# A change to a kernel

A Trainium2 kernel in raw Bass. Each change is traced through the code before it is run; then its result is given, and at the end why.

## The inputs

The reference program's inputs, by name, type and shape:

~~~text
x: float32 [8, 256, 1024]
itok_B_0_2: int32 [8]
itok_B_0_23: int32 [8]
L0_cond_W: float32 [1024, 1024]
L0_cond_lora_A: float32 [5, 1024, 32]
L0_cond_lora_B_w: float32 [1024, 32]
L1_cond_W: float32 [1024, 1024]
L1_cond_b: float32 [1024]
L1_cond_lora_As: float32 [32, 1024, 16]
L1_cond_lora_Bs: float32 [32, 16, 1024]
~~~

## The kernel

This version passes the check below.

~~~python
from contextlib import ExitStack
import concourse.bass as bass
from concourse import mybir
F32 = mybir.dt.float32
F32R = mybir.dt.float32r
I32 = mybir.dt.int32
ALU = mybir.AluOpType
COPY = mybir.ActivationFunctionType.Copy
P = 128
LORA0_SCALE = 16 / 32
LORA1_SCALE = 32 / 16
def two_layer_lora_kernel(nc, x, label0, slot1, w0, a0, b0w, w1, bias, a1, b1, out):
    B, S, D = x.shape
    NL, _, R0 = a0.shape
    NS, _, R1 = a1.shape
    KT = D // P
    ST = S // P
    CH = S
    PAIRS = D // CH
    G1 = B * R1
    NC = D + G1
    BLK = NC // 3
    H = D // 2
    UB = 48
    ONE = UB
    assert (S, D, R0, R1, B) == (256, 1024, 32, 16, 8)
    base = (nc.sbuf_base + 31) // 32 * 32
    HK = KT // 2
    V_HI, V_LO = 0, KT * NC * 4
    R_HI, R_LO = 2 * KT * NC * 4, 3 * KT * NC * 4
    LHS_HI = 4 * KT * NC * 4
    SLOT = KT * CH * 4
    LHS_LO = LHS_HI + 2 * SLOT
    RAW = LHS_LO + 2 * SLOT
    B0_ST = RAW + 2 * SLOT
    B0_RAW = B0_ST + KT * P * 4
    EYE = B0_RAW + KT * R0 * 4
    V_SUM = EYE + P * 4
    P_HI = V_SUM + 3 * BLK * 4
    P_LO = P_HI + D * 4
    Y = P_LO + D * 4
    SMALL = Y + 4 * H * 4
    OP = HK * H * 4
    def at(name, shape, dt, offset):
        size = 4
        for n in shape[1:]:
            size *= n
        assert base + offset + size <= nc.sbuf_usable_end
        return nc.alloc_sbuf_tensor_at(name, shape, dt, offset=base + offset)
    v_hi = at("v_hi", [P, KT, NC], F32R, V_HI)
    v_lo = at("v_lo", [P, KT, NC], F32R, V_LO)
    eye = at("eye", [P, P], F32, EYE)
    index = at("index", [1, 2 * B], I32, SMALL)
    index_f = at("index_f", [1, 2 * B], F32, SMALL + 64)
    index_wrap = at("index_wrap", [1, 2 * B], F32, SMALL + 128)
    index_ok = at("index_ok", [1, 2 * B], I32, SMALL + 192)
    b0a1 = at("b0a1", [R0, R1], F32, SMALL + 256)
    b0a1_all = at("b0a1_all", [R0, G1], F32, SMALL + 320)
    w1_raw = at("w1_raw", [P, KT, KT, P], F32, V_LO)
    a1_raw = at("a1_raw", [P, KT, B, R1], F32, V_LO + KT * D * 4)
    r_hi = at("r_hi", [P, KT, NC], F32R, R_HI)
    r_lo = at("r_lo", [P, KT, NC], F32R, R_LO)
    lhs_hi = at("lhs_hi", [P, 2, KT, CH], F32R, LHS_HI)
    lhs_lo = at("lhs_lo", [P, 2, KT, CH], F32R, LHS_LO)
    raw = at("raw", [P, 2, KT * CH], F32, RAW)
    b0_st = at("b0_st", [P, KT, P], F32R, B0_ST)
    b0_raw = at("b0_raw", [P, KT, R0], F32, B0_RAW)
    v_sum = at("v_sum", [P, 3, BLK], F32, V_SUM)
    t1_sum = at("t1_sum", [P, HK, H], F32, Y)
    t2_sum = at("t2_sum", [P, HK, H], F32, RAW + SLOT)
    t4_sum = at("t4_sum", [P, HK, H], F32, LHS_LO + SLOT)
    t3_sum = [at("t3_sum0", [P, 2, H], F32, P_HI),
              at("t3_sum1", [P, 2, H], F32, LHS_HI + SLOT)]
    t_hi = at("t_hi", [P, 4, HK, H], F32R, R_HI)
    t_lo = at("t_lo", [P, 4, HK, H], F32R, R_HI + 4 * OP)
    xt = at("xt", [P, 4, HK, P], F32, R_HI + 8 * OP)
    q = at("q", [R0, NC], F32, R_HI + 3 * OP)
    q_part = at("q_part", [R0, NC], F32, R_HI + 7 * OP)
    s_hi = at("s_hi", [P, 4, HK, P], F32R, LHS_HI + SLOT)
    s_lo = at("s_lo", [P, 4, HK, P], F32R, LHS_LO + SLOT)
    s_sum = at("s_sum", [P, 4, HK, P], F32, RAW + SLOT)
    ac = at("ac", [P, KT, P], F32R, B0_ST)
    a0_raw = at("a0_raw", [P, KT, R0], F32, B0_RAW)
    u_st = at("u_st", [P, S], F32R, V_SUM)
    u_sum = at("u_sum", [64, S], F32, V_SUM + S * 4)
    u_part = at("u_part", [64, S], F32, V_SUM + 2 * S * 4)
    p_hi = at("p_hi", [P, D], F32R, P_HI)
    p_lo = at("p_lo", [64, D], F32R, P_LO)
    b1_raw = at("b1_raw", [P, D], F32, P_LO)
    y = at("y", [P, 4, H], F32, Y)
    m1_sum = at("m1_sum", [P, H], F32, V_HI + 0 * NC * 4 + H * 4)
    u2_sum = at("u2_sum", [P, H], F32, V_HI + 1 * NC * 4 + H * 4)
    z_sum = at("z_sum", [P, H], F32, V_HI + 2 * NC * 4 + H * 4)
    with ExitStack() as ctx:
        bank = [ctx.enter_context(nc.psum_tensor(f"bank{n}", [P, 512], F32)) for n in range(8)]
        def sem(name):
            return ctx.enter_context(nc.semaphore(name))
        index_in = sem("index_in")
        b0_in = sem("b0_in")
        w1_in = [sem(f"w1_in{k}") for k in range(KT)]
        w0_in = [sem(f"w0_in{g}") for g in range(4)]
        a1_in = sem("a1_in")
        raw_in = [sem(f"raw_in{s}") for s in range(2)]
        bias_in = sem("bias_in")
        a0_in = sem("a0_in")
        b1_in = sem("b1_in")
        y_out = [sem(f"y_out{n}") for n in range(4)]
        index_steps = sem("index_steps")
        eye_steps = sem("eye_steps")
        b0_zero = sem("b0_zero")
        b0_hi_made = sem("b0_hi_made")
        b0_lo_made = sem("b0_lo_made")
        w1_eyed = sem("w1_eyed")
        w1_turned = sem("w1_turned")
        r_hi_made = sem("r_hi_made")
        r_lo_made = sem("r_lo_made")
        w0_hi_made = sem("w0_hi_made")
        w0_lo_made = sem("w0_lo_made")
        v_done = sem("v_done")
        v_sum1 = sem("v_sum1")
        v_sum2 = sem("v_sum2")
        v_hi_made = sem("v_hi_made")
        v_lo_made = sem("v_lo_made")
        q_done = sem("q_done")
        q_part_made = sem("q_part_made")
        q_made = sem("q_made")
        b0a1_all_made = sem("b0a1_all_made")
        t1_steps = sem("t1_steps")
        t2_steps = sem("t2_steps")
        t3_steps = sem("t3_steps")
        t4_steps = sem("t4_steps")
        t_hi_made = [sem(f"t{j + 1}_hi_made") for j in range(4)]
        t_lo_made = [sem(f"t{j + 1}_lo_made") for j in range(4)]
        x_turned = sem("x_turned")
        xt_made = sem("xt_made")
        a_hi_made = [sem(f"a_hi_made{g}") for g in range(4)]
        a_lo_made = [sem(f"a_lo_made{g}") for g in range(4)]
        s_sum_made = sem("s_sum_made")
        s_hi_made = [sem(f"s_hi_made{j}") for j in range(4)]
        s_lo_made = [sem(f"s_lo_made{j}") for j in range(4)]
        b1_zeroed = sem("b1_zeroed")
        ac_zeroed = sem("ac_zeroed")
        u_zeroed = sem("u_zeroed")
        ac_a0h_made = sem("ac_a0h_made")
        ac_a0l_made = sem("ac_a0l_made")
        ac_c_made = sem("ac_c_made")
        p_q_made = sem("p_q_made")
        p_ql_made = sem("p_ql_made")
        b1_hi_made = sem("b1_hi_made")
        b1_lo_made = sem("b1_lo_made")
        u_done = sem("u_done")
        u_part_made = sem("u_part_made")
        u_sum_made = sem("u_sum_made")
        corr_done = sem("corr_done")
        h_made = sem("h_made")
        u_hi_made = sem("u_hi_made")
        u_lo_made = sem("u_lo_made")
        m1_done = sem("m1_done")
        m6_done = sem("m6_done")
        m5_done = sem("m5_done")
        m7_done = sem("m7_done")
        m1_made = sem("m1_made")
        u2_made = sem("u2_made")
        z_made = sem("z_made")
        z2_made = sem("z2_made")
        c_done = [sem(f"c_done{n}") for n in range(4)]
        c_made = [sem(f"c_made{n}") for n in range(4)]
        block = ctx.enter_context(nc.Block())
        V_ORDER = [(0, 0), (0, 1), (1, 0), (1, 1), (0, 2), (1, 2)]
        V_BANK = {(e, c): bank[3 * e + c] for e, c in V_ORDER}
        Q_BANK = [bank[3], bank[4], bank[2]]
        BANK_A, BANK_B, BANK_C, BANK_D, BANK_E, U_BANK = bank[:6]
        TURN_BANK = [bank[6], bank[7]]
        V_ALL = 6 * PAIRS
        C11, C12, C21, C22 = range(4)
        def quarter(t, g):
            return t[:, 0, HK * (g % 2):HK * (g % 2) + HK, P * (g // 2):P * (g // 2) + P]
        def v_part(t, r, c, kk):
            k = HK * r + 2 * kk
            return t[:, k:k + 2, H * c:H * c + H]
        @block.sync
        def _(sp):
            sp.dma_start(index[0:1, 0:B], label0.rearrange("(o b) -> o b", o=1)).then_inc(index_in, 16)
            sp.dma_start(index[0:1, B:2 * B], slot1.rearrange("(o b) -> o b", o=1)).then_inc(index_in, 16)
            w1_v = w1.rearrange("(t p) k -> p t k", p=P)
            w0_v = w0.rearrange("(t p) i -> p t i", p=P)
            raw_w0 = raw[:, :, :].rearrange("p s (t i) -> p s t i", t=KT)
            for k in range(KT):
                sp.dma_start(w1_raw[:, k, :, :], w1_v[:, :, P * k:P * k + P]).then_inc(w1_in[k], 16)
                if k % 2 == 0:
                    sp.dma_start(raw_w0[:, 0, k:k + 2, :], w0_v[:, k:k + 2, 0:CH]).then_inc(w0_in[k // 2], 16)
            sp.dma_start(raw_w0[:, 1, :, :], w0_v[:, :, CH:2 * CH]).then_inc(raw_in[1], 16)
            sp.wait_ge(index_steps, 4)
            for b in range(B):
                which = sp.value_load(index_ok[0:1, B + b:B + b + 1], min_val=0, max_val=NS - 1)
                src = a1[bass.DynSlice(which, 1), :, :].rearrange("o (t p) r -> p (o t) r", p=P)
                sp.dma_start(a1_raw[:, :, b, :], src).then_inc(a1_in, 16)
            sp.dma_start(b0_raw[:, :, :], b0w.rearrange("(t p) r -> p t r", p=P)).then_inc(b0_in, 16)
            for c in range(2, PAIRS):
                sp.wait_ge(w0_lo_made, 4 * (c - 1))
                sp.dma_start(raw_w0[:, c % 2, :, :], w0_v[:, :, CH * c:CH * c + CH]).then_inc(raw_in[c % 2], 16)
            def load_x(b):
                src = x[bass.DynSlice(b, 1), :, :].rearrange("o (t p) i -> p (o t) i", p=P)
                sp.dma_start(raw[:, 0, :].rearrange("p (t i) -> p t i", t=ST), src).then_inc(raw_in[0], 16)
            def load_a0(b):
                lab = sp.value_load(index_ok[0:1, bass.DynSlice(b, 1)], min_val=0, max_val=NL - 1)
                src = a0[bass.DynSlice(lab, 1), :, :].rearrange("o (t p) r -> p (o t) r", p=P)
                sp.dma_start(a0_raw[:, :, :], src).then_inc(a0_in, 16)
            def load_b1(b):
                which = sp.value_load(index_ok[0:1, bass.DynSlice(b + B, 1)], min_val=0, max_val=NS - 1)
                src = b1[bass.DynSlice(which, 1), :, :].rearrange("o r n -> (o r) n")
                sp.dma_start(b1_raw[96:96 + R1, :], src).then_inc(b1_in, 16)
            sp.wait_ge(b0_lo_made, 1)
            load_a0(0)
            sp.wait_ge(b1_zeroed, 1)
            sp.dma_start(b1_raw[96 + R1:97 + R1, :], bias.rearrange("(o n) -> o n", o=1)).then_inc(bias_in, 16)
            load_b1(0)
            sp.wait_ge(w0_lo_made, 12)
            load_x(0)
            sp.wait_ge(x_turned, 4)
            load_x(1)
            def store(b, n):
                sp.wait_ge(c_made[n], b + 1)
                dst = out[bass.DynSlice(b, 1), P * (n // 2):P * (n // 2) + P, H * (n % 2):H * (n % 2) + H]
                sp.dma_start(dst.rearrange("o p n -> (o p) n"), y[:, n, :]).then_inc(y_out[n], 16)
            def next_adapters(b):
                sp.wait_ge(ac_a0l_made, b + 1)
                load_a0(b + 1)
                sp.wait_ge(b1_lo_made, b + 1)
                load_b1(b + 1)
            def next_x(b):
                sp.wait_ge(x_turned, 4 * b + 8)
                load_x(b + 2)
            def batch(b):
                next_adapters(b)
                next_x(b)
                for n in (C11, C22, C12, C21):
                    store(b, n)
            next_adapters(0)
            next_x(0)
            for n in range(4):
                store(0, n)
            with sp.Fori(1, B - 2) as b:
                batch(b)
            next_adapters(B - 2)
            for n in (C11, C22, C12, C21):
                store(B - 2, n)
            for n in (C11, C22, C12, C21):
                store(B - 1, n)
            for n in range(4):
                sp.wait_ge(y_out[n], 16 * B)
        @block.gpsimd
        def _(pool):
            nc.gpsimd.memset(eye[:, :], 0.0).then_inc(eye_steps, 1)
            pool.wait_ge(eye_steps, 1)
            nc.gpsimd.affine_select(out=eye[:, :], in_=eye[:, :], compare_op=ALU.not_equal, fill=1.0, base=0,
                                    pattern=[[-1, P]], channel_multiplier=1).then_inc(eye_steps, 1)
            pool.wait_ge(eye_steps, 2)
            for k in range(KT):
                pool.wait_ge(w1_in[k], 16)
                nc.gpsimd.tensor_tensor(w1_raw[:, k, k, :], w1_raw[:, k, k, :], eye[:, :],
                                        ALU.add).then_inc(w1_eyed, 1)
                if k == 0:
                    nc.gpsimd.memset(b0_st[:, :, :].bitcast(F32), 0.0).then_inc(b0_zero, 1)
            pool.wait_ge(w1_eyed, KT)
            nc.gpsimd.memset(b1_raw[96:128, :], 0.0).then_inc(b1_zeroed, 1)
            pool.wait_ge(b1_zeroed, 1)
            def difference(step, total, new, old, kk, made):
                if step:
                    pool.wait_ge(made, 3 * kk + step)
                one, part, op = ((v_part(v_hi, *new, kk).bitcast(F32), v_part(v_hi, *old, kk), ALU.subtract),
                                 (total, v_part(v_lo, *old, kk), ALU.subtract),
                                 (total, v_part(v_lo, *new, kk), ALU.add))[step]
                nc.gpsimd.tensor_tensor(total, one, part.bitcast(F32), op).then_inc(made, 1)
            def t1_step(n):
                kk, step = divmod(n, 3)
                pool.wait_ge(v_lo_made, 12)
                difference(step, t1_sum[:, 2 * kk:2 * kk + 2, :], (0, 1), (0, 0), kk, t1_steps)
            def t3_step(n):
                kk, step = divmod(n, 3)
                pool.wait_ge(v_lo_made, 18 + 6 * kk)
                difference(step, t3_sum[kk][:, :, :], (1, 1), (0, 1), kk, t3_steps)
            for n in range(V_ALL):
                e, c = V_ORDER[n % 6]
                it = 2 * (n // 6) + e
                pool.wait_ge(v_sum1, n + 1)
                nc.gpsimd.tensor_tensor(v_sum[:, n % 3, :], v_sum[:, n % 3, :],
                                        r_lo[:, it, BLK * c:BLK * c + BLK].bitcast(F32),
                                        ALU.add).then_inc(v_sum2, 1)
                if 12 <= n < 18:
                    t1_step(n - 12)
                if 18 <= n < 21:
                    t3_step(n - 18)
            def adapter_columns(b):
                cols = bass.DynSlice(b * R1 + D, R1)
                nc.gpsimd.tensor_copy(ac[:, :, R0:UB], v_hi[:, :, cols].bitcast(F32)).then_inc(ac_c_made, 1)
                nc.gpsimd.tensor_copy(ac[:, :, 64 + R0:64 + UB], v_lo[:, :, cols].bitcast(F32)).then_inc(ac_c_made, 1)
            def b0a1_columns(b):
                nc.gpsimd.tensor_copy(b0a1[:, :], b0a1_all[:, bass.DynSlice(b * R1, R1)]).then_inc(ac_c_made, 1)
            def sums(b):
                def total(j, one, other, op):
                    nc.gpsimd.tensor_tensor(s_sum[:, j, :, :], one, other, op).then_inc(s_sum_made, 1)
                pool.wait_ge(xt_made, 4 * b)
                total(0, xt[:, 2, :, :], xt[:, 3, :, :], ALU.add)
                pool.wait_ge(s_sum_made, 4 * b - 3)
                total(1, s_sum[:, 0, :, :], xt[:, 0, :, :], ALU.subtract)
                total(2, xt[:, 0, :, :], xt[:, 2, :, :], ALU.subtract)
                pool.wait_ge(s_sum_made, 4 * b - 2)
                total(3, xt[:, 1, :, :], s_sum[:, 1, :, :], ALU.subtract)
            pool.wait_ge(v_done, V_ALL)
            for n in range(3, 6):
                t3_step(n)
            pool.wait_ge(q_done, 3)
            nc.gpsimd.memset(ac[:, :, :].bitcast(F32), 0.0).then_inc(ac_zeroed, 1)
            pool.wait_ge(v_lo_made, V_ALL)
            pool.wait_ge(ac_zeroed, 1)
            adapter_columns(0)
            pool.wait_ge(ac_c_made, 2)
            nc.gpsimd.memset(u_st[32:64, :].bitcast(F32), 1.0).then_inc(u_zeroed, 1)
            pool.wait_ge(u_zeroed, 1)
            nc.gpsimd.memset(u_st[96:128, :].bitcast(F32), 0.0).then_inc(u_zeroed, 1)
            pool.wait_ge(u_zeroed, 2)
            pool.wait_ge(q_made, 3)
            nc.gpsimd.tensor_copy(b0a1_all[:, :], q[:, D:NC]).then_inc(b0a1_all_made, 1)
            pool.wait_ge(b0a1_all_made, 1)
            b0a1_columns(0)
            pool.wait_ge(u_done, 1)
            adapter_columns(1)
            pool.wait_ge(corr_done, 1)
            b0a1_columns(1)
            pool.wait_ge(t_lo_made[1], 2)
            sums(1)
            def batch(b):
                pool.wait_ge(u_done, b + 1)
                adapter_columns(b + 1)
                pool.wait_ge(corr_done, b + 1)
                b0a1_columns(b + 1)
                for j in range(4):
                    pool.wait_ge(s_lo_made[j], b)
                sums(b + 1)
            with pool.Fori(1, B - 1) as b:
                batch(b)
        @block.scalar
        def _(act):
            def copy(out_ap, in_ap, made, scale=1.0):
                nc.scalar.activation(out_ap, in_ap, COPY, scale=scale).then_inc(made, 1)
            def w0_hi(c, g):
                cols = slice(2 * CH * g, 2 * CH * g + 2 * CH)
                copy(lhs_hi[:, c % 2, 2 * g:2 * g + 2, :].rearrange("p t i -> p (t i)"), raw[:, c % 2, cols],
                     w0_hi_made)
            for k in range(KT):
                for h in range(2):
                    act.wait_ge(w1_turned, 2 * k + h + 1)
                    copy(r_hi[:, k, H * h:H * h + H], TURN_BANK[h][:, :], r_hi_made)
                if k % 2 == 0:
                    act.wait_ge(w0_in[k // 2], 16)
                    w0_hi(0, k // 2)
            act.wait_ge(a1_in, 16 * B)
            copy(r_hi[:, :, D:NC], a1_raw[:, :, :, :].rearrange("p t b r -> p t (b r)"), r_hi_made, LORA1_SCALE)
            act.wait_ge(b0_in, 16)
            act.wait_ge(b0_zero, 1)
            copy(b0_st[:, :, 0:R0], b0_raw[:, :, :], b0_hi_made)
            act.wait_ge(raw_in[1], 16)
            for g in range(4):
                w0_hi(1, g)
            for n in range(V_ALL):
                e, c = V_ORDER[n % 6]
                it = 2 * (n // 6) + e
                act.wait_ge(v_sum2, n + 1)
                copy(v_hi[:, it, BLK * c:BLK * c + BLK], v_sum[:, n % 3, :], v_hi_made)
                if n % 6 == 5 and n // 6 + 2 < PAIRS:
                    pair = n // 6 + 2
                    act.wait_ge(raw_in[pair % 2], 16 * (1 + pair % 2))
                    for g in range(4):
                        w0_hi(pair, g)
                if n == 6 * 3 - 1:
                    for g in range(4):
                        act.wait_ge(x_turned, g + 1)
                        copy(quarter(lhs_hi, g), TURN_BANK[g % 2][:, :].rearrange("p (t s) -> p t s", t=HK),
                             a_hi_made[g])
            def t_high(j, kk, total):
                copy(t_hi[:, j, 2 * kk:2 * kk + 2, :], total, t_hi_made[j])
            def a0_high(b):
                act.wait_ge(a0_in, 16 * b + 16)
                copy(ac[:, :, 0:R0], a0_raw[:, :, :], ac_a0h_made)
            def b1_high(b):
                act.wait_ge(b1_in, 16 * b + 16)
                copy(p_hi[32:64, :], b1_raw[96:128, :], b1_hi_made)
                copy(p_hi[96:128, :], b1_raw[96:128, :], b1_hi_made)
            def turned(b, g):
                act.wait_ge(x_turned, 4 * b + g + 1)
                copy(xt[:, g, :, :], TURN_BANK[g % 2][:, :].rearrange("p (t s) -> p t s", t=HK), xt_made)
            def a_high(b, g):
                act.wait_ge(xt_made, 4 * b - 3 + g)
                copy(quarter(lhs_hi, g), xt[:, g, :, :], a_hi_made[g])
            def s_high(b, j):
                act.wait_ge(s_sum_made, 4 * b - 3 + j)
                copy(s_hi[:, j, :, :], s_sum[:, j, :, :], s_hi_made[j])
            act.wait_ge(q_done, 3)
            for c in range(3):
                copy(q_part[:, BLK * c:BLK * c + BLK], Q_BANK[c][64:96, 0:BLK], q_part_made, LORA0_SCALE)
            act.wait_ge(ac_zeroed, 1)
            a0_high(0)
            act.wait_ge(t3_steps, 3)
            t_high(2, 0, t3_sum[0][:, :, :])
            act.wait_ge(t1_steps, 6)
            for kk in range(2):
                t_high(0, kk, t1_sum[:, 2 * kk:2 * kk + 2, :])
            act.wait_ge(q_made, 3)
            act.wait_ge(t_lo_made[2], 1)
            copy(p_hi[0:R0, :], q[:, 0:D], p_q_made)
            copy(p_hi[64:64 + R0, :], q[:, 0:D], p_q_made)
            act.wait_ge(bias_in, 16)
            b1_high(0)
            act.wait_ge(t2_steps, 4)
            for kk in range(2):
                t_high(1, kk, t2_sum[:, 2 * kk:2 * kk + 2, :])
            act.wait_ge(u_done, 1)
            copy(u_part[:, :], U_BANK[64:128, 0:S], u_part_made)
            for g in range(2):
                turned(1, g)
            for g in range(2):
                a_high(1, g)
            act.wait_ge(h_made, 1)
            copy(u_st[0:UB, :], u_sum[0:UB, :], u_hi_made)
            a0_high(1)
            act.wait_ge(t3_steps, 6)
            t_high(2, 1, t3_sum[1][:, :, :])
            for g in range(2, 4):
                turned(1, g)
            act.wait_ge(p_ql_made, 1)
            act.wait_ge(b0a1_all_made, 1)
            act.wait_ge(t4_steps, 4)
            for kk in range(2):
                t_high(3, kk, t4_sum[:, 2 * kk:2 * kk + 2, :])
            act.wait_ge(c_done[C11], 1)
            act.wait_ge(t_lo_made[0], 2)
            act.wait_ge(t2_steps, 4)
            copy(y[:, C11, :], BANK_A[:, :], c_made[C11])
            act.wait_ge(t_lo_made[2], 2)
            act.wait_ge(t_lo_made[3], 2)
            for j in (1, 0, 2, 3):
                s_high(1, j)
            act.wait_ge(c_done[C21], 1)
            copy(y[:, C21, :], BANK_C[:, :], c_made[C21])
            act.wait_ge(c_done[C22], 1)
            a_high(1, 2)
            def batch(b, final):
                act.wait_ge(c_done[C21], b)
                act.wait_ge(c_done[C22], b)
                a_high(b, 3)
                b1_high(b)
                act.wait_ge(m1_done, b)
                act.wait_ge(c_made[C12], b)
                copy(m1_sum[:, :], BANK_A[:, :], m1_made)
                if not final:
                    act.wait_ge(a_lo_made[3], b + 1)
                    act.wait_ge(s_sum_made, 4 * b)
                    for g in range(2):
                        turned(b + 1, g)
                act.wait_ge(u_done, b + 1)
                act.wait_ge(u_sum_made, b)
                copy(u_part[:, :], U_BANK[64:128, 0:S], u_part_made)
                if not final:
                    a_high(b + 1, 0)
                    a0_high(b + 1)
                    for g in range(2, 4):
                        turned(b + 1, g)
                    a_high(b + 1, 2)
                act.wait_ge(h_made, b + 1)
                copy(u_st[0:UB, :], u_sum[0:UB, :], u_hi_made)
                if not final:
                    act.wait_ge(m5_done, b)
                    s_high(b + 1, 0)
                act.wait_ge(c_done[C11], b + 1)
                act.wait_ge(y_out[C11], 16 * b)
                copy(y[:, C11, :], BANK_A[:, :], c_made[C11])
                if not final:
                    a_high(b + 1, 1)
                    act.wait_ge(m6_done, b)
                    s_high(b + 1, 1)
                    act.wait_ge(m7_done, b)
                    s_high(b + 1, 2)
                    act.wait_ge(c_done[C12], b + 1)
                    s_high(b + 1, 3)
            with act.Fori(1, B - 1) as b:
                batch(b, False)
            batch(B - 1, True)
        @block.vector
        def _(dve):
            def tt(out_ap, one, other, op, made):
                nc.vector.tensor_tensor(out_ap, one, other, op).then_inc(made, 1)
            dve.wait_ge(index_in, 32)
            nc.vector.tensor_copy(index_f[:, :], index[:, :]).then_inc(index_steps, 1)
            dve.wait_ge(index_steps, 1)
            for n, (lo, hi) in ((NL, (0, B)), (NS, (B, 2 * B))):
                last = nc.vector.tensor_scalar(index_wrap[:, lo:hi], index_f[:, lo:hi], 0.0, float(n),
                                               ALU.is_lt, ALU.mult)
            last.then_inc(index_steps, 1)
            dve.wait_ge(index_steps, 2)
            tt(index_f[:, :], index_f[:, :], index_wrap[:, :], ALU.add, index_steps)
            dve.wait_ge(index_steps, 3)
            for n, (lo, hi) in ((NL, (0, B)), (NS, (B, 2 * B))):
                last = nc.vector.tensor_scalar(index_ok[:, lo:hi], index_f[:, lo:hi], 0.0, float(n - 1),
                                               ALU.max, ALU.min)
            last.then_inc(index_steps, 1)
            def w0_lo(c, g):
                dve.wait_ge(w0_hi_made, 4 * c + g + 1)
                cols = slice(2 * CH * g, 2 * CH * g + 2 * CH)
                hi = lhs_hi[:, c % 2, 2 * g:2 * g + 2, :].rearrange("p t i -> p (t i)").bitcast(F32)
                tt(lhs_lo[:, c % 2, 2 * g:2 * g + 2, :].rearrange("p t i -> p (t i)"), raw[:, c % 2, cols], hi,
                   ALU.subtract, w0_lo_made)
            for k in range(KT):
                for h in range(2):
                    dve.wait_ge(r_hi_made, 2 * k + h + 1)
                    tt(r_lo[:, k, H * h:H * h + H], TURN_BANK[h][:, :], r_hi[:, k, H * h:H * h + H].bitcast(F32),
                       ALU.subtract, r_lo_made)
                if k % 2 == 0:
                    w0_lo(0, k // 2)
            dve.wait_ge(r_hi_made, 2 * KT + 1)
            nc.vector.scalar_tensor_tensor(out=r_lo[:, :, D:NC],
                                           in0=a1_raw[:, :, :, :].rearrange("p t b r -> p t (b r)"),
                                           scalar=LORA1_SCALE, in1=r_hi[:, :, D:NC].bitcast(F32),
                                           op0=ALU.mult, op1=ALU.subtract).then_inc(r_lo_made, 1)
            dve.wait_ge(b0_hi_made, 1)
            tt(b0_st[:, :, 64:64 + R0], b0_raw[:, :, :], b0_st[:, :, 0:R0].bitcast(F32), ALU.subtract, b0_lo_made)
            for g in range(4):
                w0_lo(1, g)
            def v_low(n):
                e, c = V_ORDER[n % 6]
                it = 2 * (n // 6) + e
                dve.wait_ge(v_hi_made, n + 1)
                tt(v_lo[:, it, BLK * c:BLK * c + BLK], v_sum[:, n % 3, :],
                   v_hi[:, it, BLK * c:BLK * c + BLK].bitcast(F32), ALU.subtract, v_lo_made)
            def t2_step(n):
                kk, step = divmod(n, 2)
                total = t2_sum[:, 2 * kk:2 * kk + 2, :]
                if step == 0:
                    dve.wait_ge(t1_steps, 3 * kk + 3)
                    dve.wait_ge(v_lo_made, 18 + 6 * kk)
                    tt(total, v_part(v_hi, 1, 1, kk).bitcast(F32), t1_sum[:, 2 * kk:2 * kk + 2, :], ALU.subtract,
                       t2_steps)
                else:
                    dve.wait_ge(t2_steps, 2 * kk + 1)
                    tt(total, total, v_part(v_lo, 1, 1, kk).bitcast(F32), ALU.add, t2_steps)
            def t4_step(n):
                kk, step = divmod(n, 2)
                total = t4_sum[:, 2 * kk:2 * kk + 2, :]
                if step == 0:
                    dve.wait_ge(t2_steps, 2 * kk + 2)
                    tt(total, v_part(v_hi, 1, 0, kk).bitcast(F32), t2_sum[:, 2 * kk:2 * kk + 2, :], ALU.subtract,
                       t4_steps)
                else:
                    dve.wait_ge(t4_steps, 2 * kk + 1)
                    tt(total, total, v_part(v_lo, 1, 0, kk).bitcast(F32), ALU.add, t4_steps)
            for n in range(V_ALL):
                e, c = V_ORDER[n % 6]
                it = 2 * (n // 6) + e
                dve.wait_ge(v_done, n + 1)
                if n >= 3:
                    dve.wait_ge(v_lo_made, n - 2)
                tt(v_sum[:, n % 3, :], V_BANK[e, c][:, 0:BLK], r_hi[:, it, BLK * c:BLK * c + BLK].bitcast(F32),
                   ALU.add, v_sum1)
                if n % 6:
                    v_low(n - 1)
                if n == 19 or n == 20:
                    t2_step(n - 19)
                if n % 6 == 5:
                    v_low(n)
                    if n // 6 + 2 < PAIRS:
                        for g in range(4):
                            w0_lo(n // 6 + 2, g)
                if n == 6 * 3 - 1:
                    for g in range(4):
                        dve.wait_ge(a_hi_made[g], 1)
                        tt(quarter(lhs_lo, g), TURN_BANK[g % 2][:, :].rearrange("p (t s) -> p t s", t=HK),
                           quarter(lhs_hi, g).bitcast(F32), ALU.subtract, a_lo_made[g])
            def t_low(j, kk, total):
                dve.wait_ge(t_hi_made[j], kk + 1)
                tt(t_lo[:, j, 2 * kk:2 * kk + 2, :], total, t_hi[:, j, 2 * kk:2 * kk + 2, :].bitcast(F32),
                   ALU.subtract, t_lo_made[j])
            def a0_low(b):
                dve.wait_ge(ac_a0h_made, b + 1)
                tt(ac[:, :, 64:64 + R0], a0_raw[:, :, :], ac[:, :, 0:R0].bitcast(F32), ALU.subtract, ac_a0l_made)
            def b1_low(b):
                dve.wait_ge(b1_hi_made, 2 * b + 2)
                tt(p_lo[32:64, :], b1_raw[96:128, :], p_hi[96:128, :].bitcast(F32), ALU.subtract, b1_lo_made)
            def a_low(b, g):
                dve.wait_ge(a_hi_made[g], b + 1)
                tt(quarter(lhs_lo, g), xt[:, g, :, :], quarter(lhs_hi, g).bitcast(F32), ALU.subtract, a_lo_made[g])
            def s_low(b, j):
                dve.wait_ge(s_hi_made[j], b)
                tt(s_lo[:, j, :, :], s_sum[:, j, :, :], s_hi[:, j, :, :].bitcast(F32), ALU.subtract, s_lo_made[j])
            def u_total(b):
                dve.wait_ge(u_part_made, b + 1)
                tt(u_sum[:, :], U_BANK[0:64, 0:S], u_part[:, :], ALU.add, u_sum_made)
            def h_and_low(b):
                dve.wait_ge(corr_done, b + 1)
                tt(u_sum[32:UB, :], BANK_E[32:UB, 0:S], u_sum[32:UB, :], ALU.add, h_made)
                dve.wait_ge(u_hi_made, b + 1)
                tt(u_st[64:64 + UB, :], u_sum[0:UB, :], u_st[0:UB, :].bitcast(F32), ALU.subtract, u_lo_made)
            for n in (2, 3):
                t2_step(n)
            for n in range(4):
                t4_step(n)
            for c in range(3):
                dve.wait_ge(q_part_made, c + 1)
                nc.vector.scalar_tensor_tensor(out=q[:, BLK * c:BLK * c + BLK], in0=Q_BANK[c][0:R0, 0:BLK],
                                               scalar=LORA0_SCALE, in1=q_part[:, BLK * c:BLK * c + BLK],
                                               op0=ALU.mult, op1=ALU.add).then_inc(q_made, 1)
            a0_low(0)
            t_low(2, 0, t3_sum[0][:, :, :])
            for kk in range(2):
                t_low(0, kk, t1_sum[:, 2 * kk:2 * kk + 2, :])
            dve.wait_ge(p_q_made, 1)
            tt(p_lo[0:R0, :], q[:, 0:D], p_hi[0:R0, :].bitcast(F32), ALU.subtract, p_ql_made)
            b1_low(0)
            for kk in range(2):
                t_low(1, kk, t2_sum[:, 2 * kk:2 * kk + 2, :])
            u_total(0)
            for g in range(2):
                a_low(1, g)
            dve.wait_ge(u_zeroed, 2)
            h_and_low(0)
            a0_low(1)
            t_low(2, 1, t3_sum[1][:, :, :])
            dve.wait_ge(q_made, 3)
            for kk in range(2):
                t_low(3, kk, t4_sum[:, 2 * kk:2 * kk + 2, :])
            dve.wait_ge(c_done[C12], 1)
            nc.vector.tensor_copy(y[:, C12, :], BANK_B[:, :]).then_inc(c_made[C12], 1)
            for j in (1, 0, 2, 3):
                s_low(1, j)
            dve.wait_ge(c_done[C22], 1)
            nc.vector.tensor_copy(y[:, C22, :], BANK_D[:, :]).then_inc(c_made[C22], 1)
            a_low(1, 2)
            def batch(b, final):
                a_low(b, 3)
                b1_low(b)
                dve.wait_ge(m6_done, b)
                dve.wait_ge(m1_made, b)
                dve.wait_ge(c_made[C21], b)
                tt(u2_sum[:, :], BANK_B[:, :], m1_sum[:, :], ALU.add, u2_made)
                dve.wait_ge(u_lo_made, b)
                u_total(b)
                if not final:
                    a_low(b + 1, 0)
                    a0_low(b + 1)
                dve.wait_ge(m5_done, b)
                dve.wait_ge(u2_made, b)
                dve.wait_ge(c_made[C22], b)
                tt(z_sum[:, :], BANK_C[:, :], u2_sum[:, :], ALU.add, z_made)
                if not final:
                    a_low(b + 1, 2)
                dve.wait_ge(m7_done, b)
                dve.wait_ge(z_made, b)
                tt(z_sum[:, :], BANK_D[:, :], z_sum[:, :], ALU.add, z2_made)
                h_and_low(b)
                if not final:
                    s_low(b + 1, 0)
                    a_low(b + 1, 1)
                dve.wait_ge(z2_made, b)
                def quarter_out(n, ps, other):
                    dve.wait_ge(c_done[n], b + 1)
                    dve.wait_ge(y_out[n], 16 * b)
                    tt(y[:, n, :], ps[:, :], other[:, :], ALU.add, c_made[n])
                quarter_out(C22, BANK_E, z_sum)
                if not final:
                    s_low(b + 1, 1)
                    s_low(b + 1, 2)
                quarter_out(C12, BANK_C, u2_sum)
                if not final:
                    s_low(b + 1, 3)
                quarter_out(C21, BANK_D, u2_sum)
            with dve.Fori(1, B - 1) as b:
                batch(b, False)
            batch(B - 1, True)
        @block.tensor
        def _(pe):
            def mm(ps, lhsT, rhs, start, stop, more=False):
                return nc.tensor.matmul(ps, lhsT, rhs, start=start, stop=stop, skip_group_check=more)
            def chunk_products(parts, slot, cols, k, rhs_cols):
                hi = lhs_hi[:, slot, k, cols]
                lo = lhs_lo[:, slot, k, cols]
                for ps, rc in zip(parts, rhs_cols):
                    mm(ps, hi, r_hi[:, k, rc], k == 0, False)
                    mm(ps, hi, r_lo[:, k, rc], False, False)
                return [mm(ps, lo, r_hi[:, k, rc], False, k == KT - 1) for ps, rc in zip(parts, rhs_cols)]
            def turn_w1(k):
                pe.wait_ge(w1_eyed, k + 1)
                for h in range(2):
                    if k:
                        pe.wait_ge(r_lo_made, 2 * k - 1 + h)
                    for n in range(4):
                        last = nc.tensor.transpose(TURN_BANK[h][:, P * n:P * n + P], w1_raw[:, k, 4 * h + n, :],
                                                   eye[:, :])
                    last.then_inc(w1_turned, 1)
            def turn_x(g):
                for n in range(HK):
                    col = D * (g // 2) + P * (HK * (g % 2) + n)
                    last = nc.tensor.transpose(TURN_BANK[g % 2][:, P * n:P * n + P], raw[:, 0, col:col + P], eye[:, :])
                last.then_inc(x_turned, 1)
            blk = [slice(BLK * c, BLK * c + BLK) for c in range(3)]
            pair_cols = [slice(P * e, P * e + P) for e in range(2)]
            turn_w1(0)
            for k in range(KT):
                if k + 1 < KT:
                    turn_w1(k + 1)
                pe.wait_ge(r_lo_made, 2 * k + 2)
                pe.wait_ge(w0_lo_made, k // 2 + 1)
                for e in range(2):
                    done = chunk_products([V_BANK[e, c][:, 0:BLK] for c in range(2)], 0, pair_cols[e], k, blk[:2])
                    if k == KT - 1:
                        for d in done:
                            d.then_inc(v_done, 1)
            pe.wait_ge(r_lo_made, 2 * KT + 1)
            for e in range(2):
                for k in range(KT):
                    done = chunk_products([V_BANK[e, 2][:, 0:BLK]], 0, pair_cols[e], k, blk[2:])
                done[0].then_inc(v_done, 1)
            for pair in range(1, PAIRS):
                pe.wait_ge(w0_lo_made, 4 * pair + 4)
                for cs, e in (((0, 1), 0), ((0, 1), 1), ((2,), 0), ((2,), 1)):
                    pe.wait_ge(v_sum1, 6 * (pair - 1) + V_ORDER.index((e, cs[-1])) + 1)
                    for k in range(KT):
                        done = chunk_products([V_BANK[e, c][:, 0:BLK] for c in cs], pair % 2, pair_cols[e], k,
                                              [blk[c] for c in cs])
                    for d in done:
                        d.then_inc(v_done, 1)
                    if pair == PAIRS - 1 and cs[0] == 0:
                        if e == 0:
                            pe.wait_ge(raw_in[0], 32)
                        for g in (2 * e, 2 * e + 1):
                            if e:
                                pe.wait_ge(a_lo_made[g - 2], 1)
                            turn_x(g)
            pe.wait_ge(b0_lo_made, 1)
            for c in range(3):
                pe.wait_ge(v_sum1, 6 * (PAIRS - 1) + (3, 4, 5)[c])
                for k in range(KT):
                    mm(Q_BANK[c][:, 0:BLK], b0_st[:, k, :], r_hi[:, k, blk[c]], k == 0, False)
                    last = mm(Q_BANK[c][:, 0:BLK], b0_st[:, k, :], r_lo[:, k, blk[c]], False, k == KT - 1)
                last.then_inc(q_done, 1)
            halves = [slice(0, H), slice(H, D)]
            def u_product():
                for k in range(KT):
                    mm(U_BANK[:, 0:S], ac[:, k, :], lhs_hi[:, 0, k, :], k == 0, False)
                    done = mm(U_BANK[:, 0:S], ac[:, k, :], lhs_lo[:, 0, k, :], False, k == KT - 1)
                done.then_inc(u_done, 1)
            def corr():
                mm(BANK_E[32:UB, 0:S], b0a1[:, :], u_sum[0:R0, :], True, True).then_inc(corr_done, 1)
            def low_rank(ps, t, h, done, start=False, on_top=False):
                rows = slice(P * t, P * t + P)
                mm(ps[:, :], u_st[0:64, rows], p_lo[0:64, halves[h]], start, False, on_top)
                mm(ps[:, :], u_st[:, rows], p_hi[:, halves[h]], False, True, on_top).then_inc(done, 1)
            def plain(t, ks):
                for k in ks:
                    hi = lhs_hi[:, 0, k, P * t:P * t + P]
                    lo = lhs_lo[:, 0, k, P * t:P * t + P]
                    for h in range(2):
                        mm(bank[2 * t + h][:, :], hi, v_hi[:, k, halves[h]], k == 0, False)
                        mm(bank[2 * t + h][:, :], hi, v_lo[:, k, halves[h]], False, False)
                    for h in range(2):
                        mm(bank[2 * t + h][:, :], lo, v_hi[:, k, halves[h]], False, False)
            for g in range(4):
                pe.wait_ge(a_lo_made[g], 1)
            pe.wait_ge(v_lo_made, V_ALL - 6)
            plain(0, range(0, 6))
            pe.wait_ge(v_lo_made, V_ALL)
            plain(0, range(6, 8))
            pe.wait_ge(ac_a0l_made, 1)
            pe.wait_ge(ac_c_made, 2)
            u_product()
            pe.wait_ge(raw_in[0], 48)
            turn_x(0)
            turn_x(1)
            pe.wait_ge(q_made, 3)
            plain(1, range(0, 3))
            pe.wait_ge(u_sum_made, 1)
            pe.wait_ge(ac_c_made, 3)
            corr()
            plain(1, range(3, 5))
            pe.wait_ge(u_lo_made, 1)
            pe.wait_ge(p_ql_made, 1)
            pe.wait_ge(b1_lo_made, 1)
            for h in range(2):
                low_rank(bank[h], 0, h, c_done[h])
            for g in (2, 3):
                pe.wait_ge(xt_made, g - 1)
                turn_x(g)
            plain(1, range(5, 8))
            for h in range(2):
                low_rank(bank[2 + h], 1, h, c_done[2 + h])
            def product(ps, left, right, start, done=None):
                for k in range(HK):
                    (a_h, a_l), (b_h, b_l) = left(k), right(k)
                    mm(ps[:, :], a_h, b_h, start and k == 0, False, not start)
                    mm(ps[:, :], a_h, b_l, False, False, not start)
                    last = mm(ps[:, :], a_l, b_h, False, k == HK - 1, not start)
                if done is not None:
                    last.then_inc(done, 1)
            def a_of(g):
                def left(k):
                    kt, rows = HK * (g % 2) + k, slice(P * (g // 2), P * (g // 2) + P)
                    return lhs_hi[:, 0, kt, rows], lhs_lo[:, 0, kt, rows]
                return left
            def s_of(j):
                return lambda k: (s_hi[:, j - 1, k, :], s_lo[:, j - 1, k, :])
            def b_of(r, c):
                return lambda k: (v_hi[:, HK * r + k, halves[c]], v_lo[:, HK * r + k, halves[c]])
            def t_of(j):
                return lambda k: (t_hi[:, j - 1, k, :], t_lo[:, j - 1, k, :])
            def batch(b, final):
                pe.wait_ge(a_lo_made[0], b + 1)
                pe.wait_ge(c_made[C11], b)
                product(BANK_A, a_of(0), b_of(0, 0), True, m1_done)
                pe.wait_ge(s_lo_made[1], b)
                pe.wait_ge(c_made[C12], b)
                product(BANK_B, s_of(2), t_of(2), True, m6_done)
                if not final:
                    pe.wait_ge(raw_in[0], 16 * b + 48)
                    for g in (0, 1):
                        pe.wait_ge(xt_made, 4 * b - 1 + g)
                        turn_x(g)
                for g in range(1, 4):
                    pe.wait_ge(a_lo_made[g], b + 1)
                pe.wait_ge(ac_a0l_made, b + 1)
                pe.wait_ge(ac_c_made, 3 * b + 3)
                pe.wait_ge(u_sum_made, b)
                u_product()
                pe.wait_ge(s_lo_made[0], b)
                pe.wait_ge(c_made[C21], b)
                product(BANK_C, s_of(1), t_of(1), True, m5_done)
                if not final:
                    for g in (2, 3):
                        pe.wait_ge(xt_made, 4 * b - 1 + g)
                        turn_x(g)
                pe.wait_ge(s_lo_made[2], b)
                pe.wait_ge(c_made[C22], b)
                product(BANK_D, s_of(3), t_of(3), True, m7_done)
                pe.wait_ge(m1_made, b)
                pe.wait_ge(u_sum_made, b + 1)
                mm_first = a_of(1), b_of(1, 0)
                (a_h, a_l), (b_h, b_l) = mm_first[0](0), mm_first[1](0)
                mm(BANK_A[:, :], a_h, b_h, False, False, True)
                corr()
                mm(BANK_A[:, :], a_h, b_l, False, False, True)
                mm(BANK_A[:, :], a_l, b_h, False, False, True)
                for k in range(1, HK):
                    (a_h, a_l), (b_h, b_l) = mm_first[0](k), mm_first[1](k)
                    mm(BANK_A[:, :], a_h, b_h, False, False, True)
                    mm(BANK_A[:, :], a_h, b_l, False, False, True)
                    mm(BANK_A[:, :], a_l, b_h, False, k == HK - 1, True)
                pe.wait_ge(u_lo_made, b + 1)
                pe.wait_ge(b1_lo_made, b + 1)
                low_rank(BANK_A, 0, 0, c_done[C11], on_top=True)
                low_rank(BANK_E, 1, 1, c_done[C22], start=True)
                pe.wait_ge(s_lo_made[3], b)
                pe.wait_ge(z_made, b)
                product(BANK_C, s_of(4), b_of(1, 1), False)
                low_rank(BANK_C, 0, 1, c_done[C12], on_top=True)
                pe.wait_ge(z2_made, b)
                product(BANK_D, a_of(3), t_of(4), False)
                low_rank(BANK_D, 1, 0, c_done[C21], on_top=True)
            for j in range(4):
                pe.wait_ge(t_lo_made[j], 2)
            with pe.Fori(1, B - 1) as b:
                batch(b, False)
            batch(B - 1, True)
_INS = ["x", "itok_B_0_2", "itok_B_0_23", "L0_cond_W", "L0_cond_lora_A", "L0_cond_lora_B_w",
        "L1_cond_W", "L1_cond_b", "L1_cond_lora_As", "L1_cond_lora_Bs"]
def kernel(**inputs):
    import numpy as _np
    import concourse.bacc as _bacc
    from concourse import mybir as _mybir
    from concourse.bass_utils import run_bass_kernel_spmd as _run
    nc = _bacc.Bacc("TRN2", target_bir_lowering=False, num_devices=1,
                     dynamic_dma_scratch_size=1024)
    arrays, args = {}, []
    for name in _INS:
        a = _np.ascontiguousarray(inputs[name])
        arrays[f"in_{name}"] = a
        args.append(nc.dram_tensor(f"in_{name}", a.shape, _mybir.dt.from_np(a.dtype), kind="ExternalInput").ap())
    out = nc.dram_tensor("out", inputs["x"].shape, _mybir.dt.float32, kind="ExternalOutput").ap()
    two_layer_lora_kernel(nc, *args, out)
    r = _run(nc, [arrays], core_ids=[0])
    return r.results[0]["out"]
~~~

## The check

Each version is built for the chip and then run in the instruction-level simulator with its race detector on. The run must end, and the outputs must be finite and agree with the reference within bounds. A version can fail by a data race, a semaphore race, a deadlock, NaN or inf, wrong values, a read of memory that it has not written, or a refusal by the build. The simulator fills memory that was never written with NaN and refuses most reads of bytes that still belong to an earlier tile. The race detector takes semaphore waits and drains, with what follows from them, as order. Queue order serves between TensorE's matmuls and transposes, except in the row-tile case below; on another engine it does not order a compute instruction's write after an earlier compute instruction's read, whatever the distance. It also counts as data races, when nothing orders them, two engines on one PSUM bank and 32-partition quadrant, reads included; two matmuls from different row tiles of one tiling mode into one bank and quadrant; and two Pool instructions in which different Q7 cores both read or both write the same 16 partitions, the cores being counted from each operand's start partition. A wait on an engine's compute instruction covers its earlier compute instructions. Most reads of SBUF or PSUM bytes last written under another tensor's name are refused, padding included.

## Change 1, to the kernel above

~~~diff
--- before.py
+++ after.py
@@ -97,6 +97,7 @@
             return ctx.enter_context(nc.semaphore(name))
         index_in = sem("index_in")
         b0_in = sem("b0_in")
+        w1_first_in = sem("w1_first_in")
         w1_in = [sem(f"w1_in{k}") for k in range(KT)]
         w0_in = [sem(f"w0_in{g}") for g in range(4)]
         a1_in = sem("a1_in")
@@ -180,15 +181,19 @@
             return t[:, k:k + 2, H * c:H * c + H]
         @block.sync
         def _(sp):
-            sp.dma_start(index[0:1, 0:B], label0.rearrange("(o b) -> o b", o=1)).then_inc(index_in, 16)
-            sp.dma_start(index[0:1, B:2 * B], slot1.rearrange("(o b) -> o b", o=1)).then_inc(index_in, 16)
             w1_v = w1.rearrange("(t p) k -> p t k", p=P)
             w0_v = w0.rearrange("(t p) i -> p t i", p=P)
             raw_w0 = raw[:, :, :].rearrange("p s (t i) -> p s t i", t=KT)
+            sp.dma_start(w1_raw[:, 0, 0:HK, :], w1_v[:, 0:HK, 0:P]).then_inc(w1_first_in, 16)
+            sp.dma_start(w1_raw[:, 0, HK:KT, :], w1_v[:, HK:KT, 0:P]).then_inc(w1_in[0], 16)
             for k in range(KT):
-                sp.dma_start(w1_raw[:, k, :, :], w1_v[:, :, P * k:P * k + P]).then_inc(w1_in[k], 16)
+                if k:
+                    sp.dma_start(w1_raw[:, k, :, :], w1_v[:, :, P * k:P * k + P]).then_inc(w1_in[k], 16)
                 if k % 2 == 0:
                     sp.dma_start(raw_w0[:, 0, k:k + 2, :], w0_v[:, k:k + 2, 0:CH]).then_inc(w0_in[k // 2], 16)
+                if k == 1:
+                    sp.dma_start(index[0:1, 0:B], label0.rearrange("(o b) -> o b", o=1)).then_inc(index_in, 16)
+                    sp.dma_start(index[0:1, B:2 * B], slot1.rearrange("(o b) -> o b", o=1)).then_inc(index_in, 16)
             sp.dma_start(raw_w0[:, 1, :, :], w0_v[:, :, CH:2 * CH]).then_inc(raw_in[1], 16)
             sp.wait_ge(index_steps, 4)
             for b in range(B):
@@ -257,7 +262,7 @@
                                     pattern=[[-1, P]], channel_multiplier=1).then_inc(eye_steps, 1)
             pool.wait_ge(eye_steps, 2)
             for k in range(KT):
-                pool.wait_ge(w1_in[k], 16)
+                pool.wait_ge(w1_in[k] if k else w1_first_in, 16)
                 nc.gpsimd.tensor_tensor(w1_raw[:, k, k, :], w1_raw[:, k, k, :], eye[:, :],
                                         ALU.add).then_inc(w1_eyed, 1)
                 if k == 0:
@@ -307,9 +312,6 @@
                 total(2, xt[:, 0, :, :], xt[:, 2, :, :], ALU.subtract)
                 pool.wait_ge(s_sum_made, 4 * b - 2)
                 total(3, xt[:, 1, :, :], s_sum[:, 1, :, :], ALU.subtract)
-            pool.wait_ge(v_done, V_ALL)
-            for n in range(3, 6):
-                t3_step(n)
             pool.wait_ge(q_done, 3)
             nc.gpsimd.memset(ac[:, :, :].bitcast(F32), 0.0).then_inc(ac_zeroed, 1)
             pool.wait_ge(v_lo_made, V_ALL)
@@ -324,11 +326,14 @@
             nc.gpsimd.tensor_copy(b0a1_all[:, :], q[:, D:NC]).then_inc(b0a1_all_made, 1)
             pool.wait_ge(b0a1_all_made, 1)
             b0a1_columns(0)
+            for n in range(3, 6):
+                t3_step(n)
             pool.wait_ge(u_done, 1)
             adapter_columns(1)
             pool.wait_ge(corr_done, 1)
             b0a1_columns(1)
             pool.wait_ge(t_lo_made[1], 2)
+            pool.wait_ge(t4_steps, 3)
             sums(1)
             def batch(b):
                 pool.wait_ge(u_done, b + 1)
@@ -419,10 +424,10 @@
             copy(u_part[:, :], U_BANK[64:128, 0:S], u_part_made)
             for g in range(2):
                 turned(1, g)
+            act.wait_ge(h_made, 1)
+            copy(u_st[0:UB, :], u_sum[0:UB, :], u_hi_made)
             for g in range(2):
                 a_high(1, g)
-            act.wait_ge(h_made, 1)
-            copy(u_st[0:UB, :], u_sum[0:UB, :], u_hi_made)
             a0_high(1)
             act.wait_ge(t3_steps, 6)
             t_high(2, 1, t3_sum[1][:, :, :])
@@ -599,10 +604,6 @@
                 tt(u_sum[32:UB, :], BANK_E[32:UB, 0:S], u_sum[32:UB, :], ALU.add, h_made)
                 dve.wait_ge(u_hi_made, b + 1)
                 tt(u_st[64:64 + UB, :], u_sum[0:UB, :], u_st[0:UB, :].bitcast(F32), ALU.subtract, u_lo_made)
-            for n in (2, 3):
-                t2_step(n)
-            for n in range(4):
-                t4_step(n)
             for c in range(3):
                 dve.wait_ge(q_part_made, c + 1)
                 nc.vector.scalar_tensor_tensor(out=q[:, BLK * c:BLK * c + BLK], in0=Q_BANK[c][0:R0, 0:BLK],
@@ -612,16 +613,22 @@
             t_low(2, 0, t3_sum[0][:, :, :])
             for kk in range(2):
                 t_low(0, kk, t1_sum[:, 2 * kk:2 * kk + 2, :])
+            for n in (2, 3):
+                t2_step(n)
             dve.wait_ge(p_q_made, 1)
             tt(p_lo[0:R0, :], q[:, 0:D], p_hi[0:R0, :].bitcast(F32), ALU.subtract, p_ql_made)
             b1_low(0)
             for kk in range(2):
                 t_low(1, kk, t2_sum[:, 2 * kk:2 * kk + 2, :])
             u_total(0)
+            for n in (0, 1):
+                t4_step(n)
+            dve.wait_ge(u_zeroed, 2)
+            h_and_low(0)
             for g in range(2):
                 a_low(1, g)
-            dve.wait_ge(u_zeroed, 2)
-            h_and_low(0)
+            for n in (2, 3):
+                t4_step(n)
             a0_low(1)
             t_low(2, 1, t3_sum[1][:, :, :])
             dve.wait_ge(q_made, 3)
@@ -686,13 +693,19 @@
                     mm(ps, hi, r_hi[:, k, rc], k == 0, False)
                     mm(ps, hi, r_lo[:, k, rc], False, False)
                 return [mm(ps, lo, r_hi[:, k, rc], False, k == KT - 1) for ps, rc in zip(parts, rhs_cols)]
+            pe.wait_ge(eye_steps, 2)
+            for n in range(16):
+                nc.tensor.transpose(TURN_BANK[1][:, P * (n % 4):P * (n % 4) + P], eye[:, :], eye[:, :])
             def turn_w1(k):
-                pe.wait_ge(w1_eyed, k + 1)
                 for h in range(2):
+                    pe.wait_ge(w1_first_in if k == 0 and h == 0 else w1_in[k], 16)
                     if k:
                         pe.wait_ge(r_lo_made, 2 * k - 1 + h)
-                    for n in range(4):
-                        last = nc.tensor.transpose(TURN_BANK[h][:, P * n:P * n + P], w1_raw[:, k, 4 * h + n, :],
+                    for tile in sorted(range(HK * h, HK * h + HK), key=lambda o: o == k):
+                        if tile == k:
+                            pe.wait_ge(w1_eyed, k + 1)
+                        n = tile - HK * h
+                        last = nc.tensor.transpose(TURN_BANK[h][:, P * n:P * n + P], w1_raw[:, k, tile, :],
                                                    eye[:, :])
                     last.then_inc(w1_turned, 1)
             def turn_x(g):
~~~

### Trace

1. Hunks in order.
- New semaphore `w1_first_in`.
- SP: w1 chunk 0 is split into tiles 0:4 (`w1_first_in`) and 4:8 (`w1_in[0]`). The two index loads move behind chunk 1.
- Pool: the k=0 eye add waits on `w1_first_in`. `pool.wait_ge(v_done, V_ALL)` goes. `t3_step(3..5)` moves behind `b0a1_columns(0)`. `sums(1)` gains `pool.wait_ge(t4_steps, 3)`.
- ACT: the `u_hi_made` copy moves ahead of `a_high(1, 0..1)`.
- DVE: `t2_step(2,3)`, `t4_step(0..3)` and `a_low(1, 0..1)` move later.
- PE: 16 transposes of `eye` into `TURN_BANK[1]`. `turn_w1` waits on the DMA semaphores, and takes tile k last in its half, behind `w1_eyed`.

2. Split load. Can a wait be met by the wrong DMA? Each half has its own semaphore, raised by 16 once. The Trainium skill's DMA page says only the full 16 means all data landed, and every new wait asks for 16. Pool's k=0 add touches `w1_raw[:, 0, 0, :]`, in the first half. PE h=0 reads tiles 0..3 after `w1_first_in`, and h=1 reads tiles 4..7 after `w1_in[0]`. `index_in` still receives 32, and DVE waits for 32.

3. `turn_w1`, tile order. k=0, h=0: order 1, 2, 3, then `wait_ge(w1_eyed, 1)`, then 0. h=1: tiles 4..7 have no eye added. k=3, h=0: 0, 1, 2, wait 4, 3. k=4: h=0 reads 0..3 after `w1_in[4]`; h=1 reads 5, 6, 7, waits for 5, then reads 4. k=7: 4, 5, 6, wait 8, 7. Does PE read a tile that Pool is changing? Pool writes only tile (k, k), and that read follows `w1_eyed`. The output column is `n = tile - HK * h`, so each transpose keeps its old place. The increment sits on the last transpose issued, and the skill says matmuls complete in program order, so `w1_turned` still covers all four. Bank reuse keeps `r_lo_made >= 2k-1+h`, which follows ACT's read through `r_hi_made`.

4. Warm-up. Does `eye` exist, and can anyone read bank 7 meanwhile? `pe.wait_ge(eye_steps, 2)` follows the memset and the affine_select. Bank 7's first reader is ACT at `w1_turned >= 2`, after those transposes in PE order. All use full rows, so no second row tile arises. Out, in and identity are F32 of [128,128], as in `turn_w1`. Bank 7 is then rewritten over all 512 columns by h=1.

5. `v_lo` shares bytes with `w1_raw`. Its first write follows `v_hi_made`, `v_sum2`, `v_sum1` and `v_done`, thus all PE transposes of w1, which themselves waited on both DMA halves. Ordered.

6. Removed `v_done` wait. `t3_sum[1]` lies at LHS_HI+SLOT, the slot 1 of `lhs_hi` that PE reads for pair 3. What now holds the Pool write back? Pool passes `wait_ge(q_done, 3)`, raised by PE after every v product; a wait covers PE's earlier instructions. `ac`'s memset had the same `q_done` wait and keeps it. `t3_step(3)` waits `v_lo_made` 18+6=24; steps 4 and 5 wait `t3_steps` 4 and 5.

7. Can the moved t3 steps read overwritten bytes, or clash between Q7 cores? They read v rows (0,1) and (1,1) for k = 2, 3 and 6, 7. `z_sum` overlays row 2, but DVE's batch write follows `t_low(2,1)`, which needs `t_hi_made[2]` 2, hence `t3_steps` 6. The `u_st` memsets started at partitions 32 and 96, where cores are counted afresh, but `wait_ge(u_zeroed, 2)` precedes. Other neighbours start at partition 0.

8. `t2_sum` against `s_sum`, both at RAW+SLOT. `t4_step(0)` and `t4_step(2)` read `t2_sum`, now later than `t_lo_made[1]`. Would Pool's `sums(1)` overwrite it under them? `wait_ge(t4_steps, 3)` means n = 0, 1, 2 are finished; n = 3 reads only `t4_sum` and `v_lo`. The remaining readers, `t2_step(1)`, `t2_step(3)`, `t_high(1)` and `t_low(1)`, lie under `t_lo_made[1]` 2. No gap is left.

9. `t1_sum` against `y`. `t2_step(2)` reads `t1_sum` later than before. ACT's C11 write still waits `t2_steps` 4. DVE's C12 write needs order after its own reads: `t2_step(3)` waits `t2_steps` 3, which is n=2 complete, and `c_done[C12]` follows `p_ql_made` and `b1_lo_made`, behind `t_low(0)`. C21 and C22 come later still.

10. `t4_sum` against `s_lo`. `s_low(1, j)` waits `s_hi_made[j]`, which ACT raises after `t_lo_made[3]` 2, so `t_low(3)` is done. `t3_sum[1]` against `s_hi`: ACT waits `t_lo_made[2]` 2 first. `t4_step(0)` waits `t2_steps` 2 and `t4_step(2)` waits 4, so operands are complete; each second step waits for the first (`2 * kk + 1`). DVE has already seen `v_done` 24, so PE's reads of `lhs_lo` slot 1 are over.

11. ACT reorder. `a_high(1, 0..1)` overwrites slot 0, columns 0:128, read by `plain(0)` and `u_product`. `u_done` 1 was waited for before, and `plain(1)` reads columns 128:256. `a_low` follows `a_hi_made` 2. The `u_st` copy waits `h_made`, behind DVE's `u_zeroed` 2, so both memsets precede it.

12. Deadlock? DVE: q, `a0_low`, `t_low(2,0)`, `t_low(0)`, `t2(2,3)`, p_lo, `b1_low`, `t_low(1)`, `u_total`, `t4(0,1)`, h. ACT's `t2_steps` 4 is met before DVE asks for `t_hi_made[1]`. h needs `corr_done`, for which PE needs `q_made`, `u_sum_made` 1 and `ac_c_made` 3; Pool gives the third before its t3 steps. ACT then writes `u_st`, DVE makes `u_lo_made`, ACT does `a_high`, DVE `a_low` and `t4(2,3)`. ACT's `a0_high(1)` needs `a0_in` 32, from SP after `ac_a0l_made` 1. ACT's `t3_steps` 6 needs Pool, whose steps sit before its `u_done` wait. `turned(1, 2..3)` needs PE past `low_rank`, which needs `u_lo_made`, `p_ql_made` and `b1_lo_made`, all earlier on DVE. `t4_steps` 4 is reached without ACT's `t_high(3)`. Pool's `t4_steps` 3 needs nothing from `sums`. `xt_made` reaches 4 without Pool beyond the t3 steps. No cycle shows.

13. Weighing. No fault was found. The riskiest access is `sums(1)` writing over `t2_sum` while the later t4 steps read it; `pool.wait_ge(t4_steps, 3)` closes it. Next is the late `t3_sum[1]` write, closed by `pool.wait_ge(q_done, 3)`. The values computed are unchanged, so a pass is expected.

Verdict before the run: it passes the check (chance of passing: 90 in 100).

### Result

The version passed the check.

## Why change 1 passed

A near version failed with a data race:

~~~text
RaceCondition: Single-core race (core 0)
WRITE(s_sum_80) without proper synchronization with prior op READ(t2_sum_69) which is DVE instruction #115, but this WRITE is only synchronized with DVE instructions through #112.
Prior Instruction I-1159 : DVE TensorTensor wait:S[t2_steps]>=4 out=[dt.float32@t4_sum_70_set+1024:[[2048, 128], [1, 1024]]] in=[dt.float32@v_hi_49_set+6912:[[9216, 128], [1152, 2], [1, 512]], dt.float32@t2_sum_69_set+1024:[[2048, 128], [1, 1024]]] op=AluOpType.subtract  update:S[t4_steps]++1
[cut]
~~~

From that version to this one (the hunks that bear on the fault; 4 others are left out):

~~~diff
--- before.py
+++ after.py
@@ -329,4 +334,5 @@
             b0a1_columns(1)
             pool.wait_ge(t_lo_made[1], 2)
+            pool.wait_ge(t4_steps, 3)
             sums(1)
             def batch(b):
~~~

The easiest place to break was Pool's `sums(1)`. `s_sum` and `t2_sum` both sit at `RAW + SLOT`, and the change moves every `t4_step` behind `t_low(1, ...)`. In the kernel before the change all four stood before `t_low(1, ...)`, so `pool.wait_ge(t_lo_made[1], 2)` already covered their reads; after the move it no longer does.

The new `pool.wait_ge(t4_steps, 3)` restores the order. Count 3 means n = 0, 1, 2 have finished, and `t4_step(3)` does not read `t2_sum`.

The near version lacks that line. Its message names a `s_sum` write against DVE instruction #115, which waits `t2_steps` >= 4 and reads `t2_sum` at +1024: `t4_step(2)`. Pool was ordered only through #112. Counting back over the two `a_low(1, g)` gives the `u_lo_made` subtraction as #112, so likely the path was `u_lo_made`, PE's `turn_x(2)` and `turn_x(3)`, then `xt_made` 4. `t4_step(0)` is earlier and so already covered.

The rule comes from the check's text: the detector takes semaphore waits, with what follows from them, as order, and these are two engines on the same SBUF bytes. The 4 other differing hunks are not printed; the heading of the diff leaves them out as not bearing on the fault.

The trace in hindsight. The forecast was right. Step 8 decided it: it asked whether `sums(1)` could overwrite `t2_sum` under the moved reads and closed that with `wait_ge(t4_steps, 3)`, and step 13 ranked it riskiest. The near run confirms that the danger was real for `t4_step(2)`. The pass also settles, for the simulator, the late `t3_sum[1]` write (step 6), the split `w1` load (steps 2 and 3) and the absence of a deadlock (step 12). Behaviour on a chip is not run.

To carry over. When reads of a buffer move later on one engine, recheck each semaphore by which another engine reuses those bytes under another name: a wait that covered the reads at their old place may stop short of the last moved one.
